# A change to a kernel

A Trainium2 kernel in raw Bass. Each change is traced through the code before it is run; then its result is given, and at the end why.

## The inputs

The reference program's inputs, by name, type and shape:

~~~text
x: float32 [32, 256, 256]
adj: int32 [32, 256, 256]
L0_gnn_Wq: float32 [256, 256]
L0_gnn_Wk: float32 [256, 256]
L0_gnn_Wv: float32 [256, 256]
L0_gnn_Wo: float32 [256, 256]
L0_ffn_gate_w: float32 [1, 256, 8]
L0_ffn_experts: float32 [8, 256, 256]
L1_gnn_W1: float32 [256, 512]
L1_gnn_att_src1: float32 [4, 128]
L1_gnn_att_dst1: float32 [4, 128]
L1_gnn_b1: float32 [512]
L1_gnn_W2: float32 [512, 256]
L1_gnn_att_src2: float32 [1, 256]
L1_gnn_att_dst2: float32 [1, 256]
L1_gnn_b2: float32 [256]
L1_ffn_expert_weights: float32 [8, 256, 256]
L1_ffn_expert_biases: float32 [8, 256]
L1_ffn_mixer_w: float32 [8, 256]
L1_ffn_mixer_b: float32 [8]
~~~

## The kernel

This version passes the check below. Parts that the changes do not touch are left out, as marked.

~~~python
from contextlib import ExitStack
import concourse.bass as bass
from concourse import mybir
ALU = mybir.AluOpType
ACT = mybir.ActivationFunctionType
AX = mybir.AxisListType
F32 = mybir.dt.float32
I32 = mybir.dt.int32
F16 = mybir.dt.float16
U32 = mybir.dt.uint32
P = 128
MASKED = -1e30
LN_EPS = 1e-5
# ... lines 14 to 19 left out
class Event:
    def __init__(self, sem, n, past=None):
        self.sem, self.n, self.past = sem, n, n if past is None else past
    def now(self, i, k=None):
        return i * self.n + (self.past + (self.n if k is None else k))
    def before(self, i, k=None):
        return i * self.n + (self.past - self.n + (self.n if k is None else k))
    def after_all(self, steps):
        return self.past + self.n * steps
    def go_on(self, steps, n=None):
        return Event(self.sem, n or self.n, self.after_all(steps))
def bass_gnn_ffn_stack(nc, x, adj, adj_t, wq, wk, wv, wo, gate_w, routed_w, w1, att_src1, att_dst1, b1,
                       w2, att_src2, att_dst2, b2, expert_w, expert_b, mixer_w, mixer_b, out):
    B, N, D = x.shape
# ... lines 34 to 38 left out
    NE = gate_w.shape[2]
# ... lines 40 to 42 left out
    STEPS = B // 2
    TT = B * NT
    NTOK = B * N
    TOP = N // NE
    CH = P // NE
    SL = NE * TOP
    ST = SL // P
    QSCALE = float(DK) ** -0.5
    BIG = 2.0 * NTOK
    assert NT == 2 and KD == 2 and HC == 4 and SL == 2 * P and EM == 8 and H1 == 4 and KF == 4
    BM_COLMAX, BM_G0 = 1, 3
    BM_CG = BM_G0 + 4 * SINKHORN_ITERS - 1 + 3
    BM_TOP = BM_CG + 1 + 3 * (TOP // 8) + 1
    BM_SLOT = BM_TOP + 1 + 2 * (TOP // 8) + 5 + 2 * (TOP // 8) + 3
    BM_IDX = BM_SLOT + 1
# ... lines 58 to 66 stand in the diff
    with ExitStack() as ctx:
        stage = ctx
        def sb(name, shape, dt=F32):
            return stage.enter_context(nc.sbuf_tensor(name, shape, dt))
        events = []
        def event(name, n=1):
            events.append(Event(ctx.enter_context(nc.semaphore(name)), n))
            return events[-1]
        def events2(name, n=1):
            return [event(f"{name}_{g}", n) for g in range(2)]
# ... lines 77 to 82 left out
        minus_half = sb("minus_half", [P, NT])
# ... lines 84 to 103 left out
        x_in = pair("x_in", [P, NT, D])
        adj_in = pair("adj_in", [P, NT, N], I32)
        x_keep = pair("x_keep", [P, NT, D])
        stats = pair("stats", [P, NT, 6])
        mv = pair("mv", [P, NT, 2])
        var = pair("var", [P, NT])
        rstd = pair("rstd", [P, NT])
# ... lines 111 to 167 left out
        dest_u = sb("dest_u", [P, ST], U32)
        xg = sb("xg", [P, ST, D])
        zr = sb("zr", [P, ST, D])
# ... lines 171 to 207 left out
        def z_turn(g):
            return big[g][:, 0, :].rearrange("p (t n) -> p t n", n=N)
        bank = [big[1][:, b, :] for b in range(2)]
        def bank2(g):
            return bank[g].rearrange("p (t n) -> p t n", n=N)
# ... lines 213 to 223 left out
        x_loaded, adj_loaded = events2("x_loaded", 16), events2("adj_loaded", 16)
        x_kept, adj_used = events2("x_kept"), events2("adj_used")
        z_ready, z_turned, zT_ready = events2("z_ready", 2), events2("z_turned", 2), events2("zT_ready", 2)
        var_ready, rstd_ready = events2("var_ready", 2), events2("rstd_ready", 2)
        qk_made, v_made, q_kept, k_kept_a, k_kept_v, v_hi_kept, v_lo_kept = (events2(s) for s in (
            "qk_made", "v_made", "q_kept", "k_kept_a", "k_kept_v", "v_hi_kept", "v_lo_kept"))
        scores_made, max_ready, exp_done = (events2(s, 4) for s in ("scores_made", "max_ready", "exp_done"))
# ... lines 231 to 237 stand in the diff
        vec_link = event("vec_link", LINKS_A)
        LINKS_START = 4
        z_ready_m, z_turned_m, zT_ready_m, zT_lo_ready_m, var_ready_m, rstd_ready_m = (
            [Event(e.sem, e.n, e.past + 1) for e in both] for both in (
                z_ready, z_turned, zT_ready, zT_lo_ready, var_ready, rstd_ready))
        vec_link_m = Event(vec_link.sem, LINKS_A, vec_link.past + LINKS_START)
        s_step = sem("s_step")
        s_all = sem("s_all")
        s_all2 = sem("s_all2")
        s_dma2 = sem("s_dma2")
        s_mm = sem("s_mm")
        s_dma = sem("s_dma")
# ... lines 250 to 270 stand in the diff
        masked_ready, relu_done = events2("masked_ready", 3), events2("relu_done", 3)
        gat_made, hpre_ready, hexp_done, h_ready = (events2(s, 2) for s in (
            "gat_made", "hpre_ready", "hexp_done", "h_ready"))
        h_turned, hT_ready = events2("h_turned", 2), events2("hT_ready", 2)
        xl2_made, xl2_kept, wide2_made, wide2_kept = (events2(s) for s in (
            "xl2_made", "xl2_kept", "wide2_made", "wide2_kept"))
        gat2_made, x2_ready = events2("gat2_made"), events2("x2_ready")
        z3_ready, z3_turned, z3_hi_ready, z3_lo_ready = (events2(s) for s in (
            "z3_ready", "z3_turned", "z3_hi_ready", "z3_lo_ready"))
        logits_made, shifted, mexp_done, coef_ready = (events2(s) for s in (
            "logits_made", "shifted", "mexp_done", "coef_ready"))
# ... lines 282 to 288 stand in the diff
        def apart(eng):
            eng.sem_inc(waits_over, 1)
        @block.sync
        def _(sp):
            def load(g, event_x, event_adj, src_x, src_adj):
                sp.dma_start(x_in[g][:, :, :], src_x).then_inc(event_x[g].sem, 16)
                sp.dma_start(adj_in[g][:, :, :], src_adj).then_inc(event_adj[g].sem, 16)
            def load_next(i, kept, normed, at, used, event_x, event_adj, src_x, src_adj):
                for g in range(2):
                    sp.wait_ge(kept[g].sem, kept[g].now(i))
                    apart(sp)
                    sp.wait_ge(normed[g].sem, normed[g].now(at, 1))
                    sp.wait_ge(used[g].sem, used[g].now(i))
# ... lines 302 to 311 stand in the diff
                sp.dma_start(dst[:, :, :], src.rearrange("(c p) n -> p c n", p=P)).then_inc(weights_in, 16)
            sp.dma_start(gw_sb[:, :, :], gate_w[0].rearrange("(c p) n -> p c n", p=P)).then_inc(weights_in, 16)
            load_next(0, x_kept, z_ready, 0, adj_used, x_loaded, adj_loaded,
                      lambda b: tiles(x[b]), lambda b: tiles(adj[b]))
            with sp.Fori(0, STEPS - 2) as i:
                store_x1(i)
                load_next(i + 1, x_kept, z_ready_m, i, adj_used, x_loaded, adj_loaded,
                          lambda b: tiles(x[b]), lambda b: tiles(adj[b]))
            store_x1(STEPS - 2)
            store_x1(STEPS - 1)
            for g in range(2):
                sp.wait_ge(x1_stored[g].sem, x1_stored[g].after_all(STEPS))
                sp.wait_ge(gates_kept[g].sem, gates_kept[g].after_all(STEPS))
            sp.dma_start(ew_sb[:, :, :], expert_w.rearrange("(c p) k n -> p c (k n)", p=P)).then_inc(ew_loaded, 16)
            for c in range(KD):
                sp.dma_start(rw_sb[:, c, :, :], routed_w[:, c * P:c * P + P, :].rearrange("e p n -> p e n"))\
                    .then_inc(rw_loaded, 16)
            for dst, src in ((w1_sb[:, :, :], w1.rearrange("(c p) n -> p c n", p=P)),
# ... lines 330 to 339 left out
                sp.dma_start(dst, src).then_inc(weights2_in, 16)
            sp.wait_ge(zeros_ready, 4)
            sp.dma_start(eb_sb[0:EM, :], expert_b).then_inc(weights2_in, 16)
            sp.wait_ge(s_step, BM_TOP)
            sp.dma_start(cand_v_dram, top[:, :]).then_inc(s_dma2, 16)
            sp.dma_start(cand_i_dram, top_f[:, :]).then_inc(s_dma2, 16)
            sp.wait_ge(s_dma2, 2 * 16)
            sp.dma_start(cand[:, :], cand_v_dram.rearrange("(e c) k -> e (c k)", e=NE)).then_inc(s_dma2, 16)
            sp.dma_start(cand_i[:, :], cand_i_dram.rearrange("(e c) k -> e (c k)", e=NE)).then_inc(s_dma2, 16)
            sp.wait_ge(s_step, BM_SLOT)
            sp.dma_start(slots_dram.rearrange("w e k -> e w k"), slot[:, :, :]).then_inc(s_dma2, 16)
            sp.wait_ge(s_dma2, 5 * 16)
            flat = slots_dram.rearrange("w e k -> w (e k)")
            for w in range(2):
                sp.dma_start(tokg[:, w, :], flat[w].rearrange("(a p) -> p a", p=P),
                             allow_slow_non_contiguous=True).then_inc(s_dma2, 16)
            sp.dma_start(tok_row[:, :], flat[0].partition_broadcast(P)).then_inc(s_dma2, 16)
            def store_out(s):
                for g in range(2):
                    sp.wait_ge(experts_used.sem, experts_used.now(s, 8 * g + 8))
                    apart(sp)
# ... lines 361 to 374 stand in the diff
            for g in range(2):
                sp.wait_ge(out_stored[g].sem, out_stored[g].after_all(STEPS))
        @block.gpsimd
        def _(pool):
            for e in events:
                pool.sem_inc(e.sem, e.n)
            nc.gpsimd.memset(ident[:, :], 0.0).then_inc(s_pool, 1)
            nc.gpsimd.memset(ones[:, :], 1.0).then_inc(s_pool, 1)
            pool.wait_ge(s_pool, 2)
            nc.gpsimd.affine_select(out=ident[:, :], in_=ident[:, :], compare_op=ALU.not_equal, fill=1.0, base=0,
                                    pattern=[[-1, P]], channel_multiplier=1).then_inc(s_pool, 1)
            pool.wait_ge(s_pool, 3)
            nc.gpsimd.iota(chunk_base_i[:, :], pattern=[[TT // CH * P, CH], [0, TOP]], base=0,
                           channel_multiplier=0).then_inc(s_pool, 1)
            nc.gpsimd.iota(spare_i[:, :], pattern=[[P, ST]], base=NTOK, channel_multiplier=1).then_inc(s_pool, 1)
            pool.wait_ge(s_pool, 5)
            nc.gpsimd.tensor_copy(chunk_base[:, :], chunk_base_i[:, :]).then_inc(s_pool, 1)
            nc.gpsimd.tensor_copy(spare[:, :], spare_i[:, :]).then_inc(s_pool, 1)
            nc.gpsimd.memset(minus_half[:, :], -0.5).then_inc(consts_ready, 1)
            pool.wait_ge(consts_ready, 1)
            def inverse_root(i, g, k, ready, done):
                pool.wait_ge(ready[g].sem, ready[g].now(i, k))
                nc.gpsimd.tensor_tensor(rstd[g][:, :], var[g][:, :], minus_half[:, :], ALU.pow)\
                    .then_inc(done[g].sem, 1)
            def masks(i):
                for g in range(2):
                    pool.wait_ge(adj_loaded[g].sem, adj_loaded[g].now(i))
                    pool.wait_ge(o_made[g].sem, o_made[g].before(i))
                    apart(pool)
                    nc.gpsimd.tensor_scalar(mask_nm[g][:, :, :], adj_in[g][:, :, :], 0.0, MASKED,
                                            ALU.is_equal, ALU.mult).then_inc(adj_used[g].sem, 1)
            def keep_x(i):
                for g in range(2):
                    pool.wait_ge(x_loaded[g].sem, x_loaded[g].now(i))
                    pool.wait_ge(x1_ready[g].sem, x1_ready[g].before(i))
                    apart(pool)
                    nc.gpsimd.tensor_copy(x_keep[g][:, :, :], x_in[g][:, :, :]).then_inc(x_kept[g].sem, 1)
# ... lines 412 to 424 left out
            pool.wait_ge(s_step, BM_COLMAX)
            nc.gpsimd.partition_all_reduce(colmax[:, :], col[:, :], P, bass.bass_isa.ReduceOp.max)\
                .then_inc(s_pool, 1)
            pool.wait_ge(ew_scaled, 2)
            nc.gpsimd.tensor_tensor(ew_lo[:, :, :], ew_sb[:, :, :], ew_hi[:, :, :], ALU.subtract)\
                .then_inc(weights2_ready, 1)
            pool.wait_ge(s_step, BM_IDX)
            for g in range(2):
                pool.wait_ge(x1_stored[g].sem, x1_stored[g].after_all(STEPS))
            for a in range(ST):
                nc.gpsimd.indirect_dma_start(out=xg[:, a, :], out_offset=None, in_=x1_dram[0:NTOK, :],
                                             in_offset=bass.IndirectOffsetOnAxis(ap=tok_u[:, a:a + 1], axis=0))\
                    .then_inc(s_dma, 16)
            pool.wait_ge(s_step, BM_EQ)
            for a in range(ST):
                nc.gpsimd.affine_select(out=earlier[:, a, :], in_=same[:, a, :], compare_op=ALU.is_gt, fill=0.0,
                                        base=a * P, pattern=[[-1, SL]], channel_multiplier=1)\
                    .then_inc(s_pool, 1)
            pool.wait_ge(s_step, BM_VAR)
            nc.gpsimd.tensor_tensor(rstd[0][:, :], var[0][:, :], minus_half[:, :], ALU.pow).then_inc(s_pool, 1)
            pool.wait_ge(s_step, BM_NEW)
            for a in range(ST):
# ... lines 447 to 452 stand in the diff
                    pool.wait_ge(masked_ready[g].sem, masked_ready[g].before(s))
                    apart(pool)
                    nc.gpsimd.tensor_scalar(mask_ds[g][:, :, :], adj_in[g][:, :, :], 0.0, MASKED,
                                            ALU.is_le, ALU.mult).then_inc(adj_used2[g].sem, 1)
                    pool.wait_ge(adj_used2[g].sem, adj_used2[g].now(s))
                    apart(pool)
                    nc.gpsimd.affine_select(out=mask_ds[g][:, :, :], in_=mask_ds[g][:, :, :],
                                            compare_op=ALU.not_equal, fill=0.0, base=0,
                                            pattern=[[P, NT], [-1, N]], channel_multiplier=1)\
                        .then_inc(mask_ready2[g].sem, 1)
            def keep_x2(s):
                for g in range(2):
                    pool.wait_ge(x_loaded2[g].sem, x_loaded2[g].now(s))
                    pool.wait_ge(x2_ready[g].sem, x2_ready[g].before(s))
                    apart(pool)
                    nc.gpsimd.tensor_copy(x_keep[g][:, :, :], x_in[g][:, :, :]).then_inc(x_kept2[g].sem, 1)
            def second(s, nxt):
                for k in range(NT):
                    for g in range(2):
                        if k == 0:
# ... lines 473 to 475 left out
                            pool.wait_ge(negmax_ready[g].sem, negmax_ready[g].before(s))
                        else:
                            pool.wait_ge(negmax_ready[g].sem, negmax_ready[g].now(s, k))
                        nc.gpsimd.tensor_tensor(wide_masked[g][:, :, :], wide[g][:, :, :],
                                                mask_ds[g][:, k, :].unsqueeze(1).broadcast_to([P, H1, N]), ALU.add)\
# ... lines 481 to 489 stand in the diff
                    nc.gpsimd.tensor_tensor(wide_masked[g][:, 0:NT, :],
                                            wide[g][:, 0, :].unsqueeze(1).broadcast_to([P, NT, N]),
                                            mask_ds[g][:, :, :], ALU.add).then_inc(masked_ready[g].sem, 1)
# ... lines 493 to 501 stand in the diff
            second(STEPS - 1, None)
        @block.scalar
        def _(act):
# ... lines 505 to 528 left out
            def first(i, nxt):
# ... lines 530 to 549 left out
                k2 = 1 if nxt is None else 2
# ... lines 551 to 582 left out
            def turned_z2(s, g):
                act.wait_ge(z_turned2[g].sem, z_turned2[g].now(s))
                nc.scalar.activation(zT_hi[g][:, :, :], turn2(g), ACT.Copy, scale=SPLIT)\
                    .then_inc(zT_ready2[g].sem, 1)
            def second(s, e, nxt):
# ... lines 588 to 648 left out
                def keep_xl2(g):
# ... lines 650 to 654 left out
                    nc.scalar.copy(wide[g][:, 0, :], work[g][:, 0:N]).then_inc(wide2_kept[g].sem, 1)
# ... lines 656 to 678 left out
        def _(pe):
# ... lines 680 to 690 left out
            pe.wait_ge(s_pool, 3)
            def turn_z(g, made, dst, ready, i, k):
                pe.wait_ge(ready[g].sem, ready[g].now(i, k))
# ... lines 694 to 701 left out
            def queries_keys(g, ready, i):
                pe.wait_ge(ready[g].sem, ready[g].now(i, 1))
# ... lines 704 to 713 left out
            def first(i, nxt):
# ... lines 715 to 740 left out
                def values(k):
                    g, u = k % 2, k // 2
                    t, c = u // KD, u % KD
                    if u == 0:
                        pe.wait_ge(gates_kept[g].sem, gates_kept[g].before(i))
# ... lines 746 to 786 left out
                k2 = 1 if nxt is None else 2
# ... lines 788 to 793 left out
                for g in range(2):
                    pe.wait_ge(zT_lo_ready_m[g].sem, zT_lo_ready_m[g].now(i, k2))
# ... lines 796 to 810 left out
            for n in range(SINKHORN_ITERS):
                pe.wait_ge(s_step, BM_G0 + 4 * n + 1)
                nc.tensor.matmul(big[0][:, 0, 0:NE], ones[:, :], col[:, :], start=True, stop=True).then_inc(s_mm, 1)
            pe.wait_ge(s_step, BM_CG)
# ... lines 815 to 817 left out
            pe.wait_ge(s_step, BM_Z)
            transposes(work2(0), zr).then_inc(s_mm, 1)
# ... lines 820 to 826 left out
            pe.wait_ge(s_step, BM_Y)
            for a in range(ST):
                ins = product(work[0][:, a * D:a * D + D], lambda c: same[:, c, a * P:a * P + P],
                              lambda c: yr[:, c, :], ST)
# ... lines 831 to 833 left out
            pe.wait_ge(s_step, BM_NEW)
            def experts(e, m):
# ... lines 836 to 841 left out
                for w, zt in ((ew_hi, z3_hi), (ew_hi, z3_lo), (ew_lo, z3_hi)):
                    for c in range(KD):
                        ins = nc.tensor.matmul(bank[m % 2][:, :], zt[g][:, c, t * P:t * P + P],
                                               w[:, c, two * 2 * D:two * 2 * D + 2 * D], start=(n == 0), stop=(n == 5))
# ... lines 846 to 852 stand in the diff
                def ex(n=1):
                    for _ in range(n):
                        if e is not None:
# ... lines 856 to 861 left out
                def w1_product(g, t):
                    if g == 0:
                        pe.wait_ge(zT_lo_ready2[0].sem, zT_lo_ready2[0].now(s))
                        pe.wait_ge(xl2_kept[1].sem, xl2_kept[1].before(s))
# ... lines 866 to 872 left out
                def cols_product(g):
                    if g == 1:
                        pe.wait_ge(zT_lo_ready2[1].sem, zT_lo_ready2[1].now(s))
                    pe.wait_ge(x2_ready[g].sem, x2_ready[g].before(s))
# ... lines 877 to 881 left out
                def wide_rows(g):
                    pe.wait_ge(cols_kept[g].sem, cols_kept[g].now(s))
                    if g == 0:
                        pe.wait_ge(turn_kept2_a.sem, turn_kept2_a.before(s))
                        pe.wait_ge(turn_kept2_v.sem, turn_kept2_v.before(s))
# ... lines 887 to 897 left out
                for g in range(2):
                    if e is not None:
                        pe.wait_ge(z3_ready[g].sem, z3_ready[g].now(e))
                        pe.wait_ge(experts_used.sem, experts_used.before(e))
# ... lines 902 to 947 left out
                def rows2(g):
                    pe.wait_ge(xl2_kept[g].sem, xl2_kept[g].now(s))
                    source_rows(work[g][:, 0:N], lambda t: xl2[g][:, t, D:D + 1]).then_inc(wide2_made[g].sem, 1)
# ... lines 951 to 997 left out
                for g in range(2):
                    pe.wait_ge(exp_done2[g].sem, exp_done2[g].now(s, 3))
                    if nxt is not None:
                        pe.wait_ge(zT_lo_ready2[g].sem, zT_lo_ready2[g].now(nxt))
# ... lines 1002 to 1023 left out
        def _(v):
# ... lines 1025 to 1032 left out
            class Links:
                def __init__(self, ev, i):
                    self.ev, self.i, self.k = ev, i, 0
                def __call__(self, ins):
                    self.k += 1
                    ins.then_inc(self.ev.sem, 1)
                    v.wait_ge(self.ev.sem, self.ev.now(self.i, self.k))
            def moments(link, g, src, ready):
                for t in range(NT):
                    ins = nc.vector.bn_stats(stats[g][:, t, :], src[:, t, :])
                link(ins)
                apart(v)
                for t in range(NT):
                    ins = nc.vector.bn_aggr(mv[g][:, t, :], stats[g][:, t, :])
                link(ins)
                nc.vector.tensor_scalar(var[g][:, :], mv[g][:, :, 1], LN_EPS, None, ALU.add).then_inc(ready, 1)
            def normalise(g, dst, src, done):
                for t in range(NT):
                    ins = nc.vector.tensor_scalar(dst[:, t, :], src[:, t, :], mv[g][:, t, 0:1],
                                                  rstd[g][:, t:t + 1], ALU.subtract, ALU.mult)
                ins.then_inc(done, 1)
            def start_moments(link, s, g, ready):
                v.wait_ge(x_loaded[g].sem, x_loaded[g].now(s))
# ... lines 1056 to 1061 stand in the diff
                nc.vector.scalar_tensor_tensor(out=lo[g][:, :, :], in0=src, scalar=SPLIT,
                                               in1=hi[g][:, :, :], op0=ALU.mult, op1=ALU.subtract)\
                    .then_inc(zT_lo_ready[g].sem, 1)
# ... lines 1065 to 1070 left out
            def keep_v_lo(s, g):
                v.wait_ge(v_hi_kept[g].sem, v_hi_kept[g].now(s))
                nc.vector.scalar_tensor_tensor(out=v_lo[g][:, :, :], in0=turn2(g), scalar=1 / SPLIT,
                                               in1=v_hi[g][:, :, :], op0=ALU.mult, op1=ALU.subtract)\
                    .then_inc(v_lo_kept[g].sem, 1)
            def first(i, nxt, link):
                for k in range(8 + 2):
                    if k < 8:
                        g, u = k % 2, k // 2
                        v.wait_ge(scores_made[g].sem, scores_made[g].now(i, u + 1))
                        if u == 0:
                            v.wait_ge(adj_used[g].sem, adj_used[g].now(i))
# ... lines 1083 to 1090 left out
                    if k >= 2:
                        for h in range(2):
# ... lines 1093 to 1095 left out
                            both = probsT_hi[k % 2], probsT_lo[k % 2]
# ... lines 1097 to 1107 left out
                for g in range(2):
                    v.wait_ge(exp_done[g].sem, exp_done[g].now(i, 4))
                    link(nc.vector.reciprocal(rinv[g][:, :], rowsum[g][:, :]))
                    v.wait_ge(o_made[g].sem, o_made[g].now(i))
                    nc.vector.scalar_tensor_tensor(
# ... lines 1113 to 1115 left out
                        op0=ALU.max, op1=ALU.mult).then_inc(o_ready[g].sem, 1)
                if nxt is not None:
                    keep_k(nxt, 0)
                k2 = 1 if nxt is None else 2
                for g in range(2):
                    v.wait_ge(x_kept[g].sem, x_kept[g].now(i))
                    v.wait_ge(y_made[g].sem, y_made[g].now(i))
                    v.wait_ge(x1_stored[g].sem, x1_stored[g].before(i))
                    nc.vector.scalar_tensor_tensor(out=x1[g][:, :, :], in0=work2(g), scalar=1 / (SPLIT * PROB_SPLIT),
                                                   in1=x_keep[g][:, :, :], op0=ALU.mult, op1=ALU.add)\
                        .then_inc(x1_ready[g].sem, 1)
                    v.wait_ge(x1_ready[g].sem, x1_ready[g].now(i))
                    moments(link, g, x1[g], var_ready[g].sem)
                for g in range(2):
                    v.wait_ge(rstd_ready_m[g].sem, rstd_ready_m[g].now(i, k2))
                    normalise(g, z[g], x1[g], z_ready[g].sem)
                if nxt is not None:
                    keep_v_lo(nxt, 0)
                for g in range(2):
                    turned_z_lo(g, work2(g), z2T_hi, z2T_lo, zT_ready_m, i, k2)
                if nxt is not None:
                    keep_k(nxt, 1)
                    keep_v_lo(nxt, 1)
                for g in range(2):
                    v.wait_ge(gates_made[g].sem, gates_made[g].now(i))
                    nc.vector.tensor_scalar(gates[:, bass.ds(i * (2 * NT) + g * NT, NT), :],
                                            work[g][:, 0:NT * NE].rearrange("p (t e) -> p t e", e=NE),
                                            GATE_FLOOR * SPLIT ** 2, SPLIT ** -2, ALU.max, ALU.mult)\
                        .then_inc(gates_kept[g].sem, 1)
                assert link.k == LINKS_A - (LINKS_START if nxt is None else 0), link.k
            link = Links(vec_link, 0)
            for g in range(2):
# ... lines 1148 to 1154 stand in the diff
            for n, (full, hi, lo) in enumerate(((wq_sb, wq_hi, wq_lo), (wk_sb, wk_hi, wk_lo), (wv_sb, wv_hi, wv_lo),
                                                  (gw_sb, gw_hi, gw_lo))):
                nc.vector.tensor_scalar(hi[:, :, :], full[:, :, :], SPLIT, None, ALU.mult).then_inc(setup_step, 1)
                v.wait_ge(setup_step, 2 + 2 * n + 1)
                nc.vector.scalar_tensor_tensor(out=lo[:, :, :], in0=full[:, :, :], scalar=SPLIT, in1=hi[:, :, :],
                                               op0=ALU.mult, op1=ALU.subtract).then_inc(setup_step, 1)
# ... lines 1161 to 1163 left out
            with v.Fori(0, STEPS - 1) as i:
                first(i, i + 1, Links(vec_link_m, i))
            first(STEPS - 1, None, Links(vec_link_m, STEPS - 1))
            step = [0]
            def chain(ins):
                step[0] += 1
                ins.then_inc(s_step, 1)
                v.wait_ge(s_step, step[0])
# ... lines 1172 to 1195 left out
            for g in range(2):
                v.wait_ge(gates_kept[g].sem, gates_kept[g].after_all(STEPS))
                v.wait_ge(x1_stored[g].sem, x1_stored[g].after_all(STEPS))
# ... lines 1199 to 1201 left out
            v.wait_ge(s_pool, P_COLMAX)
# ... lines 1203 to 1247 left out
            v.wait_ge(s_pool, P_BASE)
# ... lines 1249 to 1272 left out
            v.wait_ge(s_pool, P_EARLIER)
# ... lines 1274 to 1279 left out
            for a in range(ST):
                chain(nc.vector.bn_stats(stats[0][:, a, :], xg[:, a, :]))
                chain(nc.vector.bn_aggr(mv[0][:, a, :], stats[0][:, a, :]))
            chain(nc.vector.tensor_scalar(var[0][:, :], mv[0][:, :, 1], LN_EPS, None, ALU.add))
            assert step[0] == BM_VAR
            v.wait_ge(s_pool, P_RSTD)
            for a in range(ST):
                chain(nc.vector.tensor_scalar(zr[:, a, :], xg[:, a, :], mv[0][:, a, 0:1], rstd[0][:, a:a + 1],
                                              ALU.subtract, ALU.mult))
            assert step[0] == BM_Z
# ... lines 1290 to 1292 left out
            for a in range(ST):
                chain(nc.vector.tensor_scalar(yr[:, a, :], work[1][:, a * D:a * D + D], tokg[:, 1, a:a + 1], None,
                                              ALU.mult))
            assert step[0] == BM_Y
            v.wait_ge(s_mm, M_SUMMED)
            for a in range(ST):
                chain(nc.vector.scalar_tensor_tensor(out=xg[:, a, :], in0=work[0][:, a * D:a * D + D],
# ... lines 1300 to 1305 stand in the diff
                    v.wait_ge(turn_made2.sem, turn_made2.now(s, 2 * g + 2))
                if k == 2:
                    v.wait_ge(turn_made2.sem, turn_made2.now(s, 4 + 2 * g + 2))
                apart(v)
                for h in range(H1 if k < NT else NT):
                    ins = nc.vector.tensor_tensor_reduce(probs[g][:, h, :], wide_masked[g][:, h, :], relu[g][:, h, :],
# ... lines 1312 to 1331 stand in the diff
                    for _ in range(n):
                        if e is None:
                            return
# ... lines 1335 to 1340 left out
                        for b in range(2):
                            ins = nc.vector.scalar_tensor_tensor(
                                out=acc[g][:, t, :], in0=bank[m % 2][:, b * D:b * D + D],
                                scalar=coef_low[g][:, t, 2 * two + b:2 * two + b + 1], in1=acc[g][:, t, :],
                                op0=ALU.mult, op1=ALU.add)
                            if b == 0:
                                expert(ins)
                        ins.then_inc(experts_used.sem, 1)
                def xl_kept(g):
                    v.wait_ge(xl_made[g].sem, xl_made[g].now(s))
                    nc.vector.tensor_scalar(xl[g][:, 0, :], big[0][:, 0, :], SPLIT ** -2, None, ALU.mult)\
# ... lines 1352 to 1355 left out
                for g in range(2):
                    if e is not None:
                        v.wait_ge(z3_turned[g].sem, z3_turned[g].now(e))
                        v.wait_ge(z3_hi_ready[g].sem, z3_hi_ready[g].now(e))
                        nc.vector.scalar_tensor_tensor(out=z3_lo[g][:, :, :], in0=bank2(g), scalar=SPLIT,
# ... lines 1361 to 1367 stand in the diff
                    for g in range(2):
                        v.wait_ge(logits_made[g].sem, logits_made[g].now(e))
                        prep(nc.vector.scalar_tensor_tensor(
                            out=mix[g][:, :, :], in0=bank[g][:, 0:NT * EM].rearrange("p (t e) -> p t e", e=EM),
                            scalar=1.0 / SPLIT ** 2, in1=mb_b[:, :].unsqueeze(1).broadcast_to([P, NT, EM]),
                            op0=ALU.mult, op1=ALU.add))
                        prep(nc.vector.tensor_reduce(mixs[g][:, :], mix[g][:, :, :], AX.X, ALU.max))
                        nc.vector.tensor_tensor(mix[g][:, :, :], mix[g][:, :, :],
                                                mixs[g][:, :].unsqueeze(2).broadcast_to([P, NT, EM]), ALU.subtract)\
                            .then_inc(shifted[g].sem, 1)
                if e is not None:
                    for g in range(2):
                        v.wait_ge(mexp_done[g].sem, mexp_done[g].now(e))
                        prep(nc.vector.tensor_reduce(mixs[g][:, :], mix[g][:, :, :], AX.X, ALU.add))
                        prep(nc.vector.reciprocal(mixs[g][:, :], mixs[g][:, :]))
                        nc.vector.tensor_tensor(coef[g][:, :, 0:EM], mix[g][:, :, :],
                                                mixs[g][:, :].unsqueeze(2).broadcast_to([P, NT, EM]), ALU.mult)\
# ... lines 1385 to 1387 left out
                if e is not None:
                    for g in range(2):
# ... lines 1390 to 1392 left out
                        v.wait_ge(out_stored[g].sem, out_stored[g].before(e))
                        v.wait_ge(mixb_made[g].sem, mixb_made[g].now(e))
                        nc.vector.tensor_tensor(acc[g][:, :, :], x2[g][:, :, :], bank2(g), ALU.add)\
# ... lines 1396 to 1402 left out
                for j in range(6):
# ... lines 1404 to 1410 left out
                        nc.vector.scalar_tensor_tensor(out=hpre[g][:, :], in0=hexp[g][:, :], scalar=1.0,
                                                       in1=hpre[g][:, :], op0=ALU.min, op1=ALU.max)\
                            .then_inc(h_ready[g].sem, 1)
# ... lines 1414 to 1421 stand in the diff
                        v.wait_ge(gat_made[g].sem, gat_made[g].now(s, k + 1))
                        if k == 1:
                            v.wait_ge(h_turned[g].sem, h_turned[g].now(s, 1))
                        for h in range(H1):
                            ins = nc.vector.scalar_tensor_tensor(
                                out=hpre[g][:, h * F1:h * F1 + F1], in0=work[g][:, h * F1:h * F1 + F1],
                                scalar=rinv[g][:, 4 * k + h:4 * k + h + 1], in1=b1_b[:, h * F1:h * F1 + F1],
                                op0=ALU.mult, op1=ALU.add)
# ... lines 1430 to 1439 stand in the diff
                        turned_z2_lo(nxt, g)
                row_max(s, 0, 2)
                ex(2)
# ... lines 1443 to 1447 left out
                att(ins)
                for g in range(2):
                    v.wait_ge(gat2_made[g].sem, gat2_made[g].now(s))
                    v.wait_ge(x_kept2[g].sem, x_kept2[g].now(s))
                    for t in range(NT):
                        ins = nc.vector.scalar_tensor_tensor(out=x2[g][:, t, :], in0=work2(g)[:, t, :],
                                                             scalar=rinv[g][:, 8 + t:9 + t], in1=b2_b[:, :],
                                                             op0=ALU.mult, op1=ALU.add)
                    att(ins)
                    nc.vector.tensor_tensor(x2[g][:, :, :], x2[g][:, :, :], x_keep[g][:, :, :], ALU.add)\
# ... lines 1458 to 1481 stand in the diff
            second(None, STEPS - 1, None)
_INS = ['x', 'adj', 'adj_t', 'L0_gnn_Wq', 'L0_gnn_Wk', 'L0_gnn_Wv', 'L0_gnn_Wo', 'L0_ffn_gate_w', 'L0_ffn_experts',
        'L1_gnn_W1', 'L1_gnn_att_src1', 'L1_gnn_att_dst1', 'L1_gnn_b1', 'L1_gnn_W2', 'L1_gnn_att_src2',
        'L1_gnn_att_dst2', 'L1_gnn_b2', 'L1_ffn_expert_weights', 'L1_ffn_expert_biases', 'L1_ffn_mixer_w',
        'L1_ffn_mixer_b']
def kernel(**inputs):
# ... lines 1488 to 1492 left out
    laid['adj_t'] = _np.transpose(inputs['adj'], (0, 2, 1))
# ... lines 1494 to 1497 left out
    for name in _INS:
        a = _np.ascontiguousarray(laid[name])
        arrays[f"in_{name}_dram"] = a
        args.append(nc.dram_tensor(f"in_{name}_dram", a.shape, _mybir.dt.from_np(a.dtype), kind="ExternalInput").ap())
    args.append(nc.dram_tensor("out_0_dram", inputs['x'].shape, _mybir.dt.float32, kind="ExternalOutput").ap())
# ... lines 1503 to 1505 left out
~~~

## The check

Each version is built for the chip and then run in the instruction-level simulator with its race detector on. The run must end, and the outputs must be finite and agree with the reference within bounds. A version can fail by a data race, a semaphore race, a deadlock, NaN or inf, wrong values, a read of memory that it has not written, or a refusal by the build. The simulator fills memory that was never written with NaN and refuses most reads of bytes that still belong to an earlier tile.

## Change 1, to the kernel above

~~~diff
--- before.py
+++ after.py
@@ -58,9 +58,12 @@
     BM_EQ = BM_IDX + ST
     BM_VAR = BM_EQ + 8 + 2 * ST + 1
     BM_Z, BM_Y, BM_NEW = BM_VAR + ST, BM_VAR + 2 * ST, BM_VAR + 3 * ST
+    BM_VAR2 = BM_NEW + 3
+    BM_Z2 = BM_VAR2 + 1
     M_CG, M_ZT, M_ROUTED, M_SUMMED = (SINKHORN_ITERS + n for n in range(1, 5))
-    P_BASE, P_COLMAX, P_EARLIER, P_RSTD = 7, 8, 8 + ST, 9 + ST
+    P_BASE, P_COLMAX, P_EARLIER, P_RSTD, P_RSTD2 = 7, 8, 8 + ST, 9 + ST, 10 + ST
     x1_dram = nc.dram_tensor("x1_dram", (NTOK + SL, D), F32, kind="Internal").ap()
+    z1_dram = nc.dram_tensor("z1_dram", (NTOK + SL, D), F32, kind="Internal").ap()
     cand_v_dram = nc.dram_tensor("cand_v_dram", (P, TOP), F32, kind="Internal").ap()
     cand_i_dram = nc.dram_tensor("cand_i_dram", (P, TOP), F32, kind="Internal").ap()
     slots_dram = nc.dram_tensor("slots_dram", (2, NE, TOP), F32, kind="Internal").ap()
@@ -231,7 +234,7 @@
         turn_made, turn_kept_v, turn_kept_a = (event(s, 16) for s in ("turn_made", "turn_kept_v", "turn_kept_a"))
         o_made, o_ready, o_turned, oT_ready = (events2(s) for s in ("o_made", "o_ready", "o_turned", "oT_ready"))
         y_made, x1_ready = events2("y_made"), events2("x1_ready")
-        x1_stored = events2("x1_stored", 16)
+        x1_stored, z_stored = events2("x1_stored", 16), events2("z_stored", 16)
         gates_made, gates_kept = events2("gates_made"), events2("gates_kept")
         LINKS_A = 10
         zT_lo_ready = events2("zT_lo_ready", 2)
@@ -250,21 +253,18 @@
         s_pool = sem("s_pool")
         rw_loaded = sem("rw_loaded")
         routed_stored = sem("routed_stored")
-        (x_loaded2, adj_loaded2, x_kept2, adj_used2, var_ready2, rstd_ready2) = (
-            [e.go_on(STEPS) for e in both] for both in (
-                x_loaded, adj_loaded, x_kept, adj_used, var_ready, rstd_ready))
-        z_ready2, z_turned2, zT_ready2, zT_lo_ready2 = (
-            [e.go_on(STEPS, 1) for e in both] for both in (z_ready, z_turned, zT_ready, zT_lo_ready))
+        x_loaded2, adj_loaded2, x_kept2, adj_used2 = (
+            [e.go_on(STEPS) for e in both] for both in (x_loaded, adj_loaded, x_kept, adj_used))
+        z_turned2, zT_ready2, zT_lo_ready2, var_ready2, rstd_ready2 = (
+            [e.go_on(STEPS, 1) for e in both] for both in (z_turned, zT_ready, zT_lo_ready, var_ready, rstd_ready))
+        z_loaded2 = [e.go_on(STEPS) for e in x1_stored]
         negmax_ready, exp_done2 = ([e.go_on(STEPS, 3) for e in both] for both in (max_ready, exp_done))
         turn_made2, turn_kept2_v, turn_kept2_a = (turn_made.go_on(STEPS, 10), turn_kept_v.go_on(STEPS, 4),
                                                   turn_kept_a.go_on(STEPS, 6))
         mask_ready2 = events2("mask_ready2")
-        LINKS_ATT = 4 + 4 + 2 * 2 + 3
-        var_ready2_m, rstd_ready2_m = ([Event(e.sem, e.n, e.past + 1) for e in both] for both in (
-            var_ready2, rstd_ready2))
+        LINKS_ATT = 4 + 2 * 2 + 3
         cols_made = events2("cols_made")
         link_att, link_prep, link_exp = vec_link.go_on(STEPS, LINKS_ATT), event("link_prep", 10), event("link_exp", 16)
-        link_att_m = Event(link_att.sem, LINKS_ATT, link_att.past + LINKS_START)
         xl_made, xl_kept_0, xl_kept_1 = events2("xl_made"), events2("xl_kept_0"), events2("xl_kept_1")
         cols_kept, wide_made, wide_kept_v, wide_kept_a = (events2(s) for s in (
             "cols_kept", "wide_made", "wide_kept_v", "wide_kept_a"))
@@ -282,7 +282,7 @@
         coef_turned, coefT_ready, mixb_made, acc_ready = (events2(s) for s in (
             "coef_turned", "coefT_ready", "mixb_made", "acc_ready"))
         experts_made, experts_used = event("experts_made", 16), event("experts_used", 16)
-        out_stored = events2("out_stored", 16)
+        out_stored = [e.go_on(STEPS) for e in z_stored]
         block = ctx.enter_context(nc.Block())
         def tiles(ap):
             return ap.rearrange("(t p) d -> p t d", p=P)
@@ -302,10 +302,15 @@
                     apart(sp)
                     load(g, event_x, event_adj, src_x((i + 1) * 2 + g), src_adj((i + 1) * 2 + g))
             def store_x1(i):
+                k2 = 1 if i is STEPS - 1 else 2
                 for g in range(2):
                     sp.wait_ge(x1_ready[g].sem, x1_ready[g].now(i))
                     sp.dma_start(tiles(x1_dram[bass.ds((i * 2 + g) * N, N), :]), x1[g][:, :, :])\
                         .then_inc(x1_stored[g].sem, 16)
+                for g in range(2):
+                    sp.wait_ge(z_ready_m[g].sem, z_ready_m[g].now(i, k2))
+                    sp.dma_start(tiles(z1_dram[bass.ds((i * 2 + g) * N, N), :]), z[g][:, :, :])\
+                        .then_inc(z_stored[g].sem, 16)
             for g in range(2):
                 load(g, x_loaded, adj_loaded, tiles(x[g]), tiles(adj[g]))
             for dst, src in ((wq_sb, wq), (wk_sb, wk), (wv_sb, wv), (wo_sb, wo)):
@@ -361,14 +366,24 @@
                     sp.dma_start(tiles(out[s * 2 + g]), acc[g][:, :, :]).then_inc(out_stored[g].sem, 16)
             def x1_of(b):
                 return tiles(x1_dram[bass.ds(b * N, N), :])
-            sp.wait_ge(routed_stored, 32)
-            for g in range(2):
-                load(g, x_loaded2, adj_loaded2, x1_of(g), tiles(adj_t[g]))
-            load_next(0, x_kept2, z_ready2, 0, adj_used2, x_loaded2, adj_loaded2,
-                      x1_of, lambda b: tiles(adj_t[b]))
+            def load2(g, b):
+                sp.dma_start(z[g][:, :, :], tiles(z1_dram[bass.ds(b * N, N), :])).then_inc(z_loaded2[g].sem, 16)
+                sp.dma_start(x_in[g][:, :, :], x1_of(b)).then_inc(x_loaded2[g].sem, 16)
+                sp.dma_start(adj_in[g][:, :, :], tiles(adj_t[b])).then_inc(adj_loaded2[g].sem, 16)
+            def load_next2(i):
+                for g in range(2):
+                    sp.wait_ge(z_turned2[g].sem, z_turned2[g].now(i))
+                    apart(sp)
+                    sp.wait_ge(x_kept2[g].sem, x_kept2[g].now(i))
+                    sp.wait_ge(adj_used2[g].sem, adj_used2[g].now(i))
+                    apart(sp)
+                    load2(g, (i + 1) * 2 + g)
+            sp.wait_ge(routed_stored, 64)
+            for g in range(2):
+                load2(g, g)
+            load_next2(0)
             with sp.Fori(0, STEPS - 2) as i:
-                load_next(i + 1, x_kept2, z_ready2, i + 1, adj_used2, x_loaded2, adj_loaded2,
-                          x1_of, lambda b: tiles(adj_t[b]))
+                load_next2(i + 1)
                 store_out(i)
             store_out(STEPS - 2)
             store_out(STEPS - 1)
@@ -447,6 +462,15 @@
                 nc.gpsimd.indirect_dma_start(out=x1_dram, in_=xg[:, a, :], in_offset=None,
                                              out_offset=bass.IndirectOffsetOnAxis(ap=dest_u[:, a:a + 1], axis=0))\
                     .then_inc(routed_stored, 16)
+            pool.wait_ge(s_step, BM_VAR2)
+            nc.gpsimd.tensor_tensor(rstd[0][:, :], var[0][:, :], minus_half[:, :], ALU.pow).then_inc(s_pool, 1)
+            pool.wait_ge(s_step, BM_Z2)
+            for g in range(2):
+                pool.wait_ge(z_stored[g].sem, z_stored[g].after_all(STEPS))
+            for a in range(ST):
+                nc.gpsimd.indirect_dma_start(out=z1_dram, in_=zr[:, a, :], in_offset=None,
+                                             out_offset=bass.IndirectOffsetOnAxis(ap=dest_u[:, a:a + 1], axis=0))\
+                    .then_inc(routed_stored, 16)
             def masks2(s):
                 for g in range(2):
                     pool.wait_ge(adj_loaded2[g].sem, adj_loaded2[g].now(s))
@@ -481,9 +505,6 @@
                             .then_inc(masked_ready[g].sem, 1)
                     if k == 0:
                         keep_x2(s)
-                if nxt is not None:
-                    for g in range(2):
-                        inverse_root(s, g, 1, var_ready2_m, rstd_ready2_m)
                 for g in range(2):
                     pool.wait_ge(wide2_kept[g].sem, wide2_kept[g].now(s))
                     pool.wait_ge(negmax_ready[g].sem, negmax_ready[g].now(s, 2))
@@ -493,9 +514,7 @@
                 if nxt is not None:
                     masks2(nxt)
                 for g in range(2):
-                    inverse_root(s, g, 1 if nxt is None else 2, var_ready2_m, rstd_ready2_m)
-            for g in range(2):
-                inverse_root(0, g, 1, var_ready2, rstd_ready2)
+                    inverse_root(s, g, 1, var_ready2, rstd_ready2)
             masks2(0)
             with pool.Fori(0, STEPS - 1) as i:
                 second(i, i + 1)
@@ -846,7 +865,7 @@
                         n += 1
                 ins.then_inc(experts_made.sem, 1)
             def turn_z2(s, g):
-                pe.wait_ge(z_ready2[g].sem, z_ready2[g].now(s))
+                pe.wait_ge(z_loaded2[g].sem, z_loaded2[g].now(s))
                 transposes(turn2(g), z[g]).then_inc(z_turned2[g].sem, 1)
             def second(s, e, nxt):
                 unit = [0]
@@ -1056,6 +1075,7 @@
                 moments(link, g, x_in[g], ready[g].sem)
             def start_normalise(g, ready, done, i):
                 v.wait_ge(ready[g].sem, ready[g].now(i, 1))
+                v.wait_ge(z_stored[g].sem, z_stored[g].before(i))
                 normalise(g, z[g], x_in[g], done[g].sem)
             def turned_z_lo(g, src, hi, lo, ready, i, k):
                 v.wait_ge(ready[g].sem, ready[g].now(i, k))
@@ -1148,7 +1168,8 @@
                 start_moments(link, 0, g, var_ready)
             assert link.k == LINKS_START
             for g in range(2):
-                start_normalise(g, rstd_ready, z_ready, 0)
+                v.wait_ge(rstd_ready[g].sem, rstd_ready[g].now(0, 1))
+                normalise(g, z[g], x_in[g], z_ready[g].sem)
             for g in range(2):
                 turned_z_lo(g, z_turn(g), zT_hi, zT_lo, zT_ready, 0, 1)
             v.wait_ge(weights_in, 5 * 16)
@@ -1300,6 +1321,20 @@
                                                      scalar=times[:, a:a + 1], in1=xg[:, a, :],
                                                      op0=ALU.mult, op1=ALU.add))
             assert step[0] == BM_NEW
+            for a in range(ST):
+                ins = nc.vector.bn_stats(stats[0][:, a, :], xg[:, a, :])
+            chain(ins)
+            for a in range(ST):
+                ins = nc.vector.bn_aggr(mv[0][:, a, :], stats[0][:, a, :])
+            chain(ins)
+            chain(nc.vector.tensor_scalar(var[0][:, :], mv[0][:, :, 1], LN_EPS, None, ALU.add))
+            assert step[0] == BM_VAR2
+            v.wait_ge(s_pool, P_RSTD2)
+            for a in range(ST):
+                ins = nc.vector.tensor_scalar(zr[:, a, :], xg[:, a, :], mv[0][:, a, 0:1], rstd[0][:, a:a + 1],
+                                              ALU.subtract, ALU.mult)
+            chain(ins)
+            assert step[0] == BM_Z2
             def row_max(s, g, k):
                 v.wait_ge(relu_done[g].sem, relu_done[g].now(s, k + 1))
                 if k == 1:
@@ -1312,20 +1347,14 @@
                                                          -SLOPE, -2 * MASKED, ALU.add, ALU.min,
                                                          negmax[g][:, k, h:h + 1])
                 ins.then_inc(negmax_ready[g].sem, 1)
-            def start_moments2(link, s, g, ready):
-                v.wait_ge(x_loaded2[g].sem, x_loaded2[g].now(s))
-                moments(link, g, x_in[g], ready[g].sem)
-            def last_normalise(g, s, k):
-                v.wait_ge(rstd_ready2_m[g].sem, rstd_ready2_m[g].now(s, k))
+            def last_normalise(g, s):
+                v.wait_ge(rstd_ready2[g].sem, rstd_ready2[g].now(s))
                 normalise(g, z3[g], x2[g], z3_ready[g].sem)
             def turned_z2_lo(s, g):
                 v.wait_ge(zT_ready2[g].sem, zT_ready2[g].now(s))
                 nc.vector.scalar_tensor_tensor(out=zT_lo[g][:, :, :], in0=turn2(g), scalar=SPLIT,
                                                in1=zT_hi[g][:, :, :], op0=ALU.mult, op1=ALU.subtract)\
                     .then_inc(zT_lo_ready2[g].sem, 1)
-            def start_normalise2(g, ready, i):
-                v.wait_ge(ready[g].sem, ready[g].now(i, 1))
-                normalise(g, z[g], x_in[g], z_ready2[g].sem)
             def second(s, e, nxt):
                 unit = [0]
                 def ex(n=1):
@@ -1361,7 +1390,7 @@
                                                        in1=z3_hi[g][:, :, :], op0=ALU.mult, op1=ALU.subtract)\
                             .then_inc(z3_lo_ready[g].sem, 1)
                         if g == 0:
-                            last_normalise(1, e, 1 if s is None else 2)
+                            last_normalise(1, e)
                     if s is not None:
                         keep_wide(g)
                 if e is not None:
@@ -1414,8 +1443,6 @@
                     if j + 1 < 4:
                         row_max(s, (j + 1) % 2, (j + 1) // 2)
                     ex(1)
-                    if nxt is not None and j in (3, 4):
-                        start_moments2(att, nxt, j - 3, var_ready2_m)
                     if 1 <= j < 5:
                         g, k = (j - 1) % 2, (j - 1) // 2
                         att(nc.vector.reciprocal(rinv[g][:, 4 * k:4 * k + 4], rowsum[g][:, 4 * k:4 * k + 4]))
@@ -1430,10 +1457,6 @@
                         ins.then_inc(hpre_ready[g].sem, 1)
                     if j == 1:
                         ex(1)
-                    if nxt is not None:
-                        if j == 5:
-                            for g in range(2):
-                                start_normalise2(g, rstd_ready2_m, s)
                 ex(1)
                 if nxt is not None:
                     for g in range(2):
@@ -1458,24 +1481,18 @@
                         .then_inc(x2_ready[g].sem, 1)
                     v.wait_ge(x2_ready[g].sem, x2_ready[g].now(s))
                     if g == 1:
-                        last_normalise(0, s, 1 if nxt is None else 2)
+                        last_normalise(0, s)
                         ex(1)
                     moments(att, g, x2[g], var_ready2[g].sem)
-                assert att.k == LINKS_ATT - (LINKS_START if nxt is None else 0), att.k
-            att = Links(link_att, 0)
-            for g in range(2):
-                start_moments2(att, 0, g, var_ready2)
-            assert att.k == LINKS_START
-            for g in range(2):
-                start_normalise2(g, rstd_ready2, 0)
+                assert att.k == LINKS_ATT, att.k
             for g in range(2):
                 turned_z2_lo(0, g)
-            att, prep, expert = Links(link_att_m, 0), None, None
+            att, prep, expert = Links(link_att, 0), None, None
             second(0, None, 1)
             with v.Fori(0, STEPS - 2) as i:
-                att, prep, expert = Links(link_att_m, i + 1), Links(link_prep, i), Links(link_exp, i)
+                att, prep, expert = Links(link_att, i + 1), Links(link_prep, i), Links(link_exp, i)
                 second(i + 1, i, i + 2)
-            att, prep, expert = (Links(link_att_m, STEPS - 1), Links(link_prep, STEPS - 2),
+            att, prep, expert = (Links(link_att, STEPS - 1), Links(link_prep, STEPS - 2),
                                  Links(link_exp, STEPS - 2))
             second(STEPS - 1, STEPS - 2, None)
             prep, expert = Links(link_prep, STEPS - 1), Links(link_exp, STEPS - 1)
~~~

### Trace

1. Hunks in order.
 - Constants: BM_VAR2, BM_Z2 and P_RSTD2 are added, with DRAM tensor `z1_dram` of (NTOK+SL, D).
 - `z_stored` is a new pair counted in 16s.
 - Layer-1 events: `var_ready2`, `rstd_ready2` and the z events continue with n=1. `z_loaded2` continues `x1_stored`. LINKS_ATT loses 4.
 - `out_stored` continues `z_stored`.
 - `store_x1` also stores `z[g]` to `z1_dram`.
 - `load2`/`load_next2` load z, x_in and adj_in. The routed wait becomes 64.
 - Pool: a second pow and a scatter of `zr` into `z1_dram`. `inverse_root` calls drop to one per step.
 - PE: `turn_z2` waits on `z_loaded2`.
 - Vector: `start_normalise` waits on `z_stored`. The prologue normalise is inlined without that wait. Routed rows get new moments and a normalise. Layer-1 start moments and normalises vanish, and the Links are rebased.

2. New constants. After BM_NEW the vector code chains stats, aggr and var, so step = BM_NEW+3 = BM_VAR2. One more chained normalise gives BM_Z2. Pool increments `s_pool` 7 times in setup, then colmax (8), ST times for `earlier` (8+ST), then rstd (9+ST), then the new pow (10+ST) = P_RSTD2. Both asserts hold.

3. Does the data flow give the same function? `z[g]` at the end of `first` is `normalise(g, z[g], x1[g], ...)`, the LayerNorm of exactly what goes to `x1_dram`. Routed rows get xg scattered by `dest_u`, and the LN of that xg scattered by the same `dest_u`. Spare indices run from NTOK to NTOK+SL-1, inside `z1_dram`. The values are equivalent.

4. Is `zr` free when rewritten? The vector queue has passed `v.wait_ge(s_mm, M_SUMMED)`, which follows the PE transposes of `zr` in the PE's program order, and matmuls complete in order. `rstd[0]` is rewritten by Pool after BM_VAR2, a chained count later than every vector read of it. Pool's pow takes SBUF operands only, which is legal, and repeats a form already used. The scatter of xg only reads xg alongside the vector reads.

5. `routed_stored`: ST=2 scatters of x and 2 of z, each 16, total 64. SP waits for 64, the full sum, so all have landed. The z scatters are issued after `z_stored.after_all(STEPS)`, so no plain store to `z1_dram` can land over a scattered row. SP's first `load2` therefore follows both the reads of `z[g]` by stores and the DRAM writes.

6. Semaphore handovers. `x1_stored` starts at 16 and reaches 16+16·STEPS. `z_loaded2.now(0)` is 32+16·STEPS, and its first increment comes after the 64 wait, hence after Pool's `x1_stored.after_all`. `out_stored.before(0)` = 16+16·STEPS, exactly the completed z stores. `vec_link`: 10 initial, 4 in the start, 10 per step for STEPS-1 steps, 6 in the last: 10+10·STEPS, where `link_att` begins. Per layer-1 step: 4 reciprocals, 4 moment links and the printed att calls fit 11, though some are in omitted lines; the removed `start_moments2` calls took exactly 4.

7. `var_ready2`/`rstd_ready2` with n=1: each step does one `moments(att, g, x2[g], ...)`, one `inverse_root(s, g, 1, ...)` and one `last_normalise`, all at `now(s)`. Counts match for s=0, a middle s and STEPS-1.

8. Can `load_next2` deadlock? For i=0 it needs z_turned2 at step 0, x_kept2 at 0 (Pool, k==0 of `second(0)`) and adj_used2 at 0. None needs the step-1 load. `turn_z2(1)` inside `second(0,...,1)` then gets its data. For later i, the loads wait on step i+1's early work, before `store_out(i)`; `acc` of step i needs only `out_stored.before(i)`, older stores. No cycle appears. Overwriting `z[g]` follows `z_turned2[g].now(i)`, the only layer-1 reader printed.

9. `store_x1` thresholds. `z_ready` begins at 2, and the prologue normalise makes it 3 = `z_ready_m.past`. Step i adds the start of i+1 (k=1), then the x1 normalise (k=2). `z_ready_m.now(i,2)` = 2i+5 is the x1 version. For the last step only one increment comes, and k2=1 gives 2(STEPS-1)+4, which is right. `i is STEPS - 1` compares small Python integers, and a loop register is never that object.

10. Who may overwrite `z[g]` while its store reads it? There are two writers in `first`.
 - Start normalise of nxt: `v.wait_ge(z_stored[g].sem, z_stored[g].before(i))`. At i=0 this is 16, the initial value. At i=1 it is 32, the store of step 0. In a middle step it is 16i+16, the store of step i-1. The x1 normalise of the same step follows on the same queue, so it is covered as well.
 - Prologue: nothing has been stored, so omitting the wait is harmless.

11. Last trip: `first(STEPS - 1, None, ...)`. Is `start_normalise` called there? Its call site is in omitted lines, but `k2 = 1 if nxt is None else 2` on `rstd_ready_m` and the assert subtracting LINKS_START show that the start moments and normalise are absent; there is no next batch. So the new wait never executes in this step. What stands before the write is `v.wait_ge(rstd_ready_m[g].sem, rstd_ready_m[g].now(i, k2))`, then `normalise(g, z[g], x1[g], z_ready[g].sem)`. The latest vector wait on `z_stored` was in step STEPS-2, for `before(STEPS-2)`, which is the store of step STEPS-3.

12. Could another edge cover the store of step STEPS-2? The vector queue waits on `x1_stored[g].before(STEPS-1)`, the x1 store of STEPS-2. SP issues both x1 stores before either z store, so even a FIFO assumption would not reach the z store, and the Trainium skill's DMA page says that completion is not FIFO per issuing engine. SP's last input loads come in `load_next(STEPS-2, ...)` of the loop's last trip, before `store_x1(STEPS-2)`, so `x_loaded` gives no edge. SP's next action, `store_x1(STEPS-1)`, waits for x1_ready, not for z_stored. Pool's `z_stored.after_all` comes much later. Since `z_stored` is a new name, an omitted unchanged line could reach it only through `start_normalise`. The DMA read of `z[g]` from STEPS-2 and the vector write in STEPS-1 are therefore unordered, for both g.

13. Weighing: counts, values, DRAM order and layer-1 handovers close. The open place is the z store of step STEPS-2 against the final x1 normalise. On a likely schedule the attention of the last step gives the DMA ample time, so values would come out right, but a detector that looks for a semaphore path finds none. The forecast is a data race on `z[g]` in the last layer-0 step.

Verdict before the run: it fails with a data race (chance of passing: 7 in 100).

### Result

The version failed with a data race.

~~~text
RaceCondition: Single-core race (core 0)
WRITE(z_0) without proper synchronization with prior op READ(z_0) that updates z_stored_0 to 256, but this WRITE only waited on z_stored_0 >= 240. The prior op is SDMA packets on HWDGE queue of SP (qSPDynamicHW) engines 0,1,2,3,4,5,6,7,8,9,10,11,12,13,14,15 (#127 on engine 0).
Prior Instruction I-145 :  SP DMACopy wait:S[z_ready_0]>=33 out=[dt.float32@z1_dram_set+1835008:[[256, 128], [32768, 2], [1, 256]]] in=[dt.float32@z_0_set:[[512, 128], [256, 2], [1, 256]]] queue=qSPDynamicHW mode=Copy oob_is_err=True cce_op=AluOpType.bypass single_packet=False ant_dge_precooked=True  update:S[z_stored_0]+=16
Current Instruction I-4255 : DVE TensorScalarPtr wait:S[rstd_ready_0]>=34 out=[dt.float32@z_0_set:[[512, 128], [1, 256]]] in=[dt.float32@x1_0_set:[[512, 128], [1, 256]], dt.float32@mv_0_set:[[4, 128], [1, 1]], dt.float32@rstd_0_set:[[2, 128], [1, 1]]] op0=AluOpType.subtract reverse0=False op1=AluOpType.mult reverse1=False apply_transpose=False is_tensor_scalar_addr=False is_scalar_tensor_tensor=False is_tensor_tensor_scan=False negate_second_output=False 
~~~

## Trying a fix

Steps 11 and 12 found this fault. In the message, 256 is `z_stored[0]` after the store of step 14 (16 + 16·15); the write in step 15 had waited only for 240, through `start_normalise` in step 14. The final x1 normalise needs its own `before(i)` wait.

~~~diff
--- before.py
+++ after.py
@@ -1149,4 +1149,5 @@
                 for g in range(2):
                     v.wait_ge(rstd_ready_m[g].sem, rstd_ready_m[g].now(i, k2))
+                    v.wait_ge(z_stored[g].sem, z_stored[g].before(i))
                     normalise(g, z[g], x1[g], z_ready[g].sem)
                 if nxt is not None:
~~~

At i = 15 the new wait asks for 256, the full count of the step-14 store, for both g. That store needs nothing from step 15, so no cycle arises. The next increment of `z_stored` follows `z_ready`, hence this wait. In earlier steps the count was already reached. The wait in `start_normalise` stays. The remaining risk is a hidden second fault in the routed rows or layer 1, whose printed handovers appear ordered. Chance of passing: 88 in 100.

The patched version passed the check.

The pass confirms the cause and shows no second fault behind it; the patched version was not run on a chip. The patch cures the fault. In earlier steps the added wait asks for a count that `start_normalise` had already awaited, so it adds no order there. It gives up no part of the change. Beside the wait on `x1_stored[g].before(i)`, earlier in `first`, it would also do.

## Why change 1 failed

The deciding rule is on the Trainium skill's DMA page: only the full completion count shows that a DMA has finished. The wait on `x1_stored` counts a different DMA. Before the change no DMA read `z[g]`, so the last normalise needed no such wait. A chip has no ordering here either, so a late store could send the last step's rows to the place of the step before. The attention work in between makes that unlikely; not run.

The trace in hindsight. The forecast was right. Step 11 decided it, and step 12 closed off the other edges. One clause is false in step 6 and one is too broad in step 12, and the forecast rests on neither. The result settles step 11's inference about the left-out call site: no `z_stored` wait above 240 precedes the last normalise. Step 12 says that an unchanged line could reach `z_stored` only through `start_normalise`. That is too broad, since `out_stored` now continues `z_stored` and an unchanged wait on `out_stored` reaches the same semaphore. The message shows that no such wait gives the missing order here. Step 6 says that some of the att calls are in omitted lines. The printed ones already make 11: four reciprocals, one `att(ins)` before the last loop over g, two more links inside it for `gat2_made` (one per g), and four links in `moments`. A further call would break the assert on `LINKS_ATT`, and the patched version passed. The message names g = 0 only; g = 1 is likely the same, by the same loop.

To carry over. When a DMA store of a reused buffer is added, check that every later compute write to that buffer is ordered after the store's full completion. Look at the peeled last trip too, where a wait placed in the prepare-next-batch code is not executed.
